# A change to a kernel

A Trainium2 kernel in raw Bass. Each change is traced through the code before it is run; then its result is given, and at the end why.

## The inputs

From the reference program:

~~~python
kernel_name = 'mk_sandwich_d2_jaxref_r8_be8f3e'
~~~

The reference program's inputs, by name, type and shape:

~~~text
L0_attn_x: float32 [4, 1024, 128]
L0_attn_Wqkv: float32 [384, 128]
L0_attn_Wout: float32 [128, 128]
L0_ffn_w_ln1: float32 [128]
L0_ffn_Wq: float32 [128, 1024]
L0_ffn_Wkva: float32 [128, 48]
L0_ffn_Wkvb: float32 [16, 512]
L0_ffn_Wo: float32 [1024, 128]
L0_ffn_w_ln2: float32 [128]
L0_ffn_Wgate: float32 [128, 8]
L0_ffn_expert_bias: float32 [8]
L0_ffn_Wg: float32 [8, 128, 64]
L0_ffn_Wu: float32 [8, 128, 64]
L0_ffn_Wd: float32 [8, 64, 128]
L0_ffn_sWg: float32 [1, 128, 64]
L0_ffn_sWu: float32 [1, 128, 64]
L0_ffn_sWd: float32 [1, 64, 128]
L1_attn_w_qkv: float32 [128, 384]
L1_ffn_U1: float32 [128, 32]
L1_ffn_V1: float32 [32, 512]
L1_ffn_b1: float32 [512]
L1_ffn_U2: float32 [512, 32]
L1_ffn_V2: float32 [32, 128]
L1_ffn_b2: float32 [128]
~~~

## The kernel

This version passes the check below. Parts that the changes do not touch are left out, as marked.

~~~python
from contextlib import ExitStack
import concourse.bass as bass
from concourse import mybir
import numpy as np
P = 128
F32 = mybir.dt.float32
BF16 = mybir.dt.bfloat16
ALU = mybir.AluOpType
ACT = mybir.ActivationFunctionType
AX_X = mybir.AxisListType.X
BATCH, T, C = 4, 1024, 128
TOK = BATCH * T
TILES = TOK // P
CH = 512
CT = CH // P
HALVES = T // CH
# ... lines 17 to 25 left out
BASE = 1
# ... lines 27 to 32 left out
RANK, DFF = 32, 512
# ... lines 34 to 66 left out
def build(nc, ins, consts, out):
    stack = ExitStack()
    with stack:
# ... lines 70 to 72 left out
        def sem(name):
            phase_sems.append(nc.alloc_semaphore(name=name))
            nc.sync.sem_inc(phase_sems[-1], BASE)
            return phase_sems[-1]
# ... lines 77 to 97 left out
        x_res = sb("x_res", [P, TILES, C])
# ... lines 99 to 103 left out
        FOLDED = ("wq_nope", "wkvb_z", "wo_nope")
        TABLES = ("cos_q", "sin_q", "cos_k", "sin_k")
        w_sb = {n: sb("w_" + n, list(a.shape)) for n, a in consts.items() if n not in FOLDED + TABLES}
        wabs = sb("wabs", [C, NQ // 2, 2, LAT, QUAD])
        wout_m = sb("wout_m", [P, 2, C])
        ps = stack.enter_context(nc.psum_tensor("ps", [P, 8, UNIT], F32))
# ... lines 110 to 125 left out
        def work(*shape, dt=F32, parts=P):
            n = int(np.prod(shape))
            words = n if dt == F32 else (n + 1) // 2
            a = area[0:parts, area_at[0]:area_at[0] + words]
            area_at[0] += words
            assert area_at[0] <= 24576
            if dt != F32:
                a = a.bitcast(dt)
            names = "abcde"[:len(shape)]
            if len(shape) > 1:
                a = a.rearrange("p (" + " ".join(names) + ") -> p " + " ".join(names),
                                **{k: v for k, v in zip(names[1:], shape[1:])})
            return a
# ... lines 139 to 145 left out
        with nc.Block() as block:
            @block.sync
            def _(sp):
                sp.dma_start(x_res[:, :, :], ins["x"].rearrange("b (t p) c -> p (b t) c", p=P)).then_inc(ld_w, 16)
                for n, w in w_sb.items():
                    sp.dma_start(w[tuple(slice(None) for _ in w.shape)], consts[n]).then_inc(ld_w, 16)
                sp.wait_ge(ld_w, 16 * (1 + len(w_sb)) + BASE)
# ... lines 153 to 166 left out
            def _(pe):
                pe.wait_ge(ld_w, 16 * (1 + len(w_sb)) + BASE)
# ... lines 169 to 191 left out
        def tiles_of(res, b, u):
            return res[:, bass.ds((b * HALVES + u) * CT, CT), :]
        class Norm:
            def __init__(self, name):
# ... lines 196 to 203 left out
                self.s_out = sem(name + "_out")
            def stats(self, dve, b, u, src):
                dve.wait_ge(self.s_ve, 2 * b + BASE)
                for t in range(CT):
                    i = nc.vector.bn_stats(self.bn[:, u, t, :], src[:, t, :])
                i.then_inc(self.s_bn, 1)
                wait_alone(dve, self.s_bn, 2 * b + u + 1)
                for t in range(CT):
                    i = nc.vector.bn_aggr(self.mv[:, u, t, :], self.bn[:, u, t, :])
                i.then_inc(self.s_mv, 1)
            def inverse(self, pool, b, u):
                wait_alone(pool, self.s_mv, 2 * b + u + 1, (self.s_out, 2 * b))
                nc.gpsimd.tensor_scalar(self.ve[:, u, :], self.mv[:, u, :, 1], EPS, None, ALU.add).then_inc(self.s_ve, 1)
                pool.wait_ge(self.s_ve, 2 * b + u + 1 + BASE)
                nc.gpsimd.tensor_tensor(self.rstd[:, u, :], self.ve[:, u, :], minus_half[:, :], ALU.pow)\
                    .then_inc(self.s_rstd, 1)
            def apply(self, dve, b, u, src, dst):
                dve.wait_ge(self.s_rstd, 2 * b + u + 1 + BASE)
                for t in range(CT):
                    i = nc.vector.tensor_scalar(dst[:, t, :], src[:, t, :], self.mv[:, u, t, 0:1],
                                                self.rstd[:, u, t:t + 1], ALU.subtract, ALU.mult)
                i.then_inc(self.s_out, 1)
        class RootMean:
            def __init__(self, name):
# ... lines 228 to 235 left out
                self.s_out = sem(name + "_out")
            def squares(self, act, b, u, src):
# ... lines 238 to 244 left out
            def inverse(self, pool, b, u):
                wait_alone(pool, self.s_ms, 2 * b + u + 1, (self.s_out, 2 * b))
                nc.gpsimd.tensor_scalar(self.ve[:, u, :], self.ms[:, u, :], EPS, None, ALU.add).then_inc(self.s_ve, 1)
                pool.wait_ge(self.s_ve, 2 * b + u + 1 + BASE)
                nc.gpsimd.tensor_tensor(self.rinv[:, u, :], self.ve[:, u, :], minus_half[:, :], ALU.pow)\
                    .then_inc(self.s_rinv, 1)
            def apply(self, act, b, u, src, dst, dst_free):
                wait_alone(act, self.s_rinv, 2 * b + u + 1, dst_free)
                for t in range(CT):
                    i = nc.scalar.activation(dst[:, t, :], src[:, t, :], ACT.Copy, scale=self.rinv[:, u, t:t + 1])
                i.then_inc(self.s_out, 1)
        def transpose_chunk(bank, src):
# ... lines 257 to 262 stand in the diff
            xn = work(2, CT, C)
            xnT = work(2, CH)
            rest = work(2, 2, CH)
            parts = work(2, 2, 3, CH, dt=BF16)
            v_pad = work(2, CT, HEADS, VW)
            s_pad = sem(name + "_pad")
            s_T = sem(name + "_T")
            s_xT = sem(name + "_xT")
# ... lines 271 to 277 left out
            s_st = [sem(name + f"_st{u}") for u in range(2)]
            with nc.Block() as block:
                @block.vector
                def _(dve):
# ... lines 282 to 284 left out
                    with dve.Fori(0, BATCH) as b:
                        for u in range(2):
                            norm.stats(dve, b, u, tiles_of(x_res, b, u))
                        for u in range(2):
                            dve.wait_ge(s_T, 2 * b + BASE)
                            norm.apply(dve, b, u, tiles_of(x_res, b, u), xn[:, u, :, :])
                        for u in range(2):
# ... lines 292 to 297 left out
                            dve.wait_ge(s_st[u], 16 * 7 * b + BASE)
# ... lines 299 to 312 left out
                def _(pe):
                    with pe.Fori(0, BATCH) as b:
                        for u in range(2):
                            pe.wait_ge(norm.s_out, 2 * b + u + 1 + BASE)
                            pe.wait_ge(s_xT, 2 * b + BASE)
                            transpose_chunk(u, xn[:, u, :, :]).then_inc(s_T, 1)
                        for u in range(2):
                            pe.wait_ge(s_xT, 2 * b + u + 1 + BASE)
# ... lines 321 to 330 left out
                def _(act):
                    with act.Fori(0, BATCH) as b:
                        for u in range(2):
                            act.wait_ge(s_T, 2 * b + u + 1 + BASE)
                            act.wait_ge(s_v, 2 * b + BASE)
                            nc.scalar.activation(xnT[:, u, :], ps[:, u, :], ACT.Copy).then_inc(s_xT, 1)
                        for u in range(2):
                            act.wait_ge(s_st[u], 16 * 7 * b + BASE)
# ... lines 339 to 347 left out
                def _(sp):
                    sp.wait_ge(s_pad, 2 + BASE)
                    with sp.Fori(0, BATCH) as b:
                        for u in range(2):
                            sp.wait_ge(s_vp, 2 * b + u + 1 + BASE)
                            sp.dma_start(
                                v8_d[bass.ds(b * T + u * CH, CH), :].rearrange("(t p) w -> p t w", p=P),
                                v_pad[:, u, :, :, :].rearrange("p t h w -> p t (h w)")).then_inc(s_st[u], 16)
                            sp.wait_ge(s_p3, 4 * b + 2 * u + 2 + BASE)
                            for s, d in enumerate((q8_d, k8_d)):
                                for part in range(3):
                                    sp.dma_start(
                                        d[bass.ds(b * NQ, NQ), :, part, :, :, u * CH:(u + 1) * CH]
                                        .rearrange("n a d h t -> n a (d h) t"),
                                        parts[:, u, s, part, :]).then_inc(s_st[u], 16)
                    for u in range(2):
                        sp.wait_ge(s_st[u], 16 * 7 * BATCH + BASE)
# ... lines 365 to 727 left out
        def finish_heads8(name, wo):
            area_at[0] = 0
            norm = Norm(name + "ln")
# ... lines 731 to 736 left out
            s_T = sem(name + "_T")
# ... lines 738 to 741 left out
            s_y = sem(name + "_y")
            s_yc = sem(name + "_yc")
            s_res = sem(name + "_res")
            s_nr = sem(name + "_nr")
            with nc.Block() as block:
                @block.sync
                def _(sp):
                    with sp.Fori(0, BATCH) as b:
                        for u in range(2):
                            sp.wait_ge(s_T, 4 * 2 * b + BASE)
# ... lines 752 to 755 left out
                def _(pe):
                    pe.sem_inc(s_rd, 0) if False else None
                    with pe.Fori(0, BATCH) as b:
                        for u in range(2):
                            pe.wait_ge(s_ld[u], 16 * (b + 1) + BASE)
                            for t in range(CT):
# ... lines 762 to 765 left out
                                i.then_inc(s_T, 1)
                        if wo is not None:
# ... lines 768 to 771 left out
                            for u in range(2):
# ... lines 773 to 777 left out
                                i.then_inc(s_y, 1)
                @block.scalar
                def _(act):
                    if wo is not None:
                        with act.Fori(0, BATCH) as b:
                            for u in range(2):
                                act.wait_ge(s_T2, 2 * b + u + 1 + BASE)
                                act.wait_ge(s_y, 2 * b + BASE)
                                nc.scalar.activation(onT[:, u, :], ps[:, 2 + u, :], ACT.Copy).then_inc(s_c2, 1)
                            for u in range(2):
                                act.wait_ge(s_y, 2 * b + u + 1 + BASE)
                                act.wait_ge(s_res, 2 * b + BASE)
                                nc.scalar.activation(y[:, u, :, :].rearrange("p a b -> p (a b)"), ps[:, 4 + u, :],
                                                     ACT.Copy).then_inc(s_yc, 1)
# ... lines 792 to 797 left out
                def _(dve):
                    dve.sem_inc(s_on, 2)
                    with dve.Fori(0, BATCH) as b:
                        for u in range(2):
                            if wo is not None:
                                dve.wait_ge(s_T2, 2 * b + BASE)
                            else:
                                dve.wait_ge(norm.s_out, 2 * b + BASE)
                            for t in range(CT):
                                dve.wait_ge(s_T, 8 * b + 4 * u + t + 1 + BASE)
# ... lines 808 to 820 left out
                        for u in range(2):
                            src = (y if wo is not None else on)[:, u, :, :]
                            norm.apply(dve, b, u, src, src)
                            dve.wait_ge(norm.s_out, 2 * b + u + 1 + BASE)
                            nc.vector.tensor_tensor(tiles_of(x_res, b, u), tiles_of(x_res, b, u), src, ALU.add)\
                                .then_inc(s_res, 1)
        def project_latent():
            name = "pl"
            area_at[0] = 0
            norm = Norm(name + "ln")
            rms = RootMean(name + "rm")
            xr = work(2, CT, C)
            xrT = work(2, CH)
            JOBS = 7
# ... lines 835 to 837 left out
            rest = work(JOBS, CH)
# ... lines 839 to 845 left out
            s_T = sem(name + "_T")
            s_xT = sem(name + "_xT")
# ... lines 848 to 857 left out
            s_st = [sem(f"{name}_st{j}") for j in range(JOBS)]
            tab = {True: ("cos_k", "sin_k"), False: ("cos_q", "sin_q")}
            def job(b, u, j):
                return b * 2 * JOBS + u * JOBS + j, (u * JOBS + j) % 2, (MD if j == 6 else P), j not in (4, 5)
            def stores(j):
                return 6 if j == JOBS - 1 else 3
# ... lines 864 to 879 stand in the diff
            with nc.Block() as block:
                @block.vector
                def _(dve):
                    nc.vector.memset(v_pad, 0.0).then_inc(s_pad, 1)
                    dve.wait_ge(s_pad, 1 + BASE)
                    nc.vector.memset(v_pad[:, :, :, LAT:LAT + 1], 1.0).then_inc(s_pad, 1)
                    dve.sem_inc(s_cs, 2)
                    dve.wait_ge(s_tab, 16 * len(TABLES) + BASE)
                    def statistics(b, u):
                        norm.stats(dve, b, u, tiles_of(x_res, b, u))
                    def apply(b, u):
                        dve.wait_ge(rms.s_out, 2 * b + BASE)
                        dve.wait_ge(s_xst[u], 16 * b + BASE)
                        norm.apply(dve, b, u, tiles_of(x_res, b, u), xx[:, u, :, :])
# ... lines 894 to 898 left out
                    def jobs(b, u, ahead):
                        dve.wait_ge(s_v, 2 * b + u + 1 + BASE)
                        dve.wait_ge(s_vst[u], 16 * b + BASE)
                        nc.vector.tensor_copy(v_pad[:, u, :, 0:LAT],
                                              ps[:, 2 + u, 0:CT * LAT].rearrange("p (t r) -> p t r", t=CT))\
                            .then_inc(s_vp, 1)
                        for j in range(JOBS):
                            n, r, rows, rot = job(b, u, j)
                            dve.wait_ge(s_mm, n + 1 + JOBS + BASE)
                            if rot:
                                dve.wait_ge(s_val, n + BASE)
                                cs, sn = tab[j == 6]
                                nc.vector.tensor_tensor(t_cos[0:rows, r, :], ps[0:rows, 4 + 2 * r, :],
                                                        table[cs][:, u * CH:(u + 1) * CH], ALU.mult)
                                nc.vector.tensor_tensor(t_sin[0:rows, r, :], ps[0:rows, 5 + 2 * r, :],
                                                        table[sn][:, u * CH:(u + 1) * CH], ALU.mult)\
                                    .then_inc(s_cs, 1)
                            else:
                                dve.wait_ge(s_r1, n + 1 + BASE)
                                nc.vector.tensor_copy(val[:, j, :], ps[:, 4 + 2 * r, :]).then_inc(s_cs, 1)
# ... lines 919 to 925 stand in the diff
                    run_chunks(dve, jobs, (statistics, apply), drain)
                @block.gpsimd
                def _(pool):
                    pool.sem_inc(rms.s_go, 1)
                    pool.sem_inc(s_val, 1)
                    pool.sem_inc(s_r1, JOBS)
                    def first_rest(b, u, j):
# ... lines 933 to 935 left out
                        nc.gpsimd.tensor_tensor(rest[0:rows, j, :], val[0:rows, j, :],
                                                parts[0:rows, j, 0, :], ALU.subtract).then_inc(s_r1, 1)
                    def jobs(b, u, ahead):
                        for j in range(JOBS):
                            n, r, rows, rot = job(b, u, j)
                            if rot:
                                wait_alone(pool, s_cs, n + 1 + 2, (s_r1, n + 1))
                                nc.gpsimd.tensor_tensor(val[0:rows, j, :], t_cos[0:rows, r, :],
                                                        t_sin[0:rows, r, :], ALU.add).then_inc(s_val, 1)
                            else:
                                pool.wait_ge(s_cs, n + 1 + 2 + BASE)
                                pool.wait_ge(s_val, n + 1 + BASE)
                                pool.sem_inc(s_val, 1)
                            old = behind(u, j, 1)
# ... lines 950 to 956 stand in the diff
                @block.tensor
                def _(pe):
                    pe.sem_inc(s_mm, JOBS)
                    def turn(b, u):
                        pe.wait_ge(rms.s_out, 2 * b + u + 1 + BASE)
                        pe.wait_ge(s_xT, 2 * b + BASE)
                        transpose_chunk(u, xr[:, u, :, :]).then_inc(s_T, 1)
                    def jobs(b, u, ahead):
                        pe.wait_ge(s_xT, 2 * b + u + 1 + BASE)
                        pe.wait_ge(s_vp, 2 * b + BASE)
                        for t in range(CT):
                            i = nc.tensor.matmul(ps[:, 2 + u, t * LAT:(t + 1) * LAT],
                                                 xrT[:, u, t * P:(t + 1) * P], w_sb["wkva"][:, 0:LAT],
                                                 start=True, stop=True)
                        i.then_inc(s_v, 1)
                        for j in range(JOBS):
                            n, r, rows, rot = job(b, u, j)
                            pe.wait_ge(s_cs, n + 1 + BASE)
                            if j < 4:
                                wa, wb = w_sb["wq_rope"][:, j, :], w_sb["wq_rope_sw"][:, j, :]
                            elif j < 6:
                                wa = wabs[:, j - 4, :, :, :].rearrange("p a b c -> p (a b c)")
                            else:
                                wa, wb = w_sb["wkva"][:, :], w_sb["wkva_sw"][:, :]
                            i = nc.tensor.matmul(ps[0:rows, 4 + 2 * r, :], wa, xrT[:, u, :], start=True, stop=True)
                            if rot:
                                i = nc.tensor.matmul(ps[0:rows, 5 + 2 * r, :], wb, xrT[:, u, :],
# ... lines 984 to 990 stand in the diff
                        act.wait_ge(norm.s_out, 2 * b + u + 1 + BASE)
                        rms.squares(act, b, u, xx[:, u, :, :])
                    def apply(b, u):
                        rms.apply(act, b, u, xx[:, u, :, :], xr[:, u, :, :], (s_T, 2 * b))
                    def copy_turned(b, u):
                        act.wait_ge(s_T, 2 * b + u + 1 + BASE)
                        act.wait_ge(s_mm, JOBS * (2 * b + u) + BASE)
                        nc.scalar.activation(xrT[:, u, :], ps[:, u, :], ACT.Copy, scale=w_sb["ln1"][:, 0:1])\
                            .then_inc(s_xT, 1)
                    def second_part(b, u, j):
                        n, r, rows, rot = job(b, u, j)
                        act.wait_ge(s_r1, n + 1 + JOBS + BASE)
                        nc.scalar.activation(parts[0:rows, j, 1, :], rest[0:rows, j, :], ACT.Copy)\
                            .then_inc(s_p2, 1)
                    def jobs(b, u, ahead):
                        for j in range(JOBS):
                            n, r, rows, rot = job(b, u, j)
                            act.wait_ge(s_val, n + 2 + BASE)
                            act.wait_ge(s_st[j], 16 * stores(j) * (2 * b + u) + BASE)
                            nc.scalar.activation(parts[0:rows, j, 0, :], val[0:rows, j, :], ACT.Copy)\
                                .then_inc(s_p1, 1)
# ... lines 1012 to 1018 stand in the diff
                    sp.wait_ge(s_pad, 2 + BASE)
                    sp.sem_inc(s_p3, JOBS)
                    for n in TABLES:
                        sp.dma_start(table[n], consts[n]).then_inc(s_tab, 16)
                    def store_xx(b, u):
                        sp.wait_ge(norm.s_out, 2 * b + u + 1 + BASE)
                        sp.dma_start(xx_d[bass.ds(b * T + u * CH, CH), :].rearrange("(t p) c -> p t c", p=P),
                                     xx[:, u, :, :]).then_inc(s_xst[u], 16)
                    def jobs(b, u, ahead):
                        sp.wait_ge(s_vp, 2 * b + u + 1 + BASE)
                        sp.dma_start(vm_d[bass.ds(b * T + u * CH, CH), :].rearrange("(t p) w -> p t w", p=P),
                                     v_pad[:, u, :, :]).then_inc(s_vst[u], 16)
                        tok = slice(u * CH, (u + 1) * CH)
                        for j in range(JOBS):
                            n, r, rows, rot = job(b, u, j)
                            wait_alone(sp, s_p3, n + 1 + JOBS)
                            if j < 4:
                                for part in range(3):
                                    sp.dma_start(qm_d[bass.ds(b * NQ + j, 1), part, LAT:MD, :, tok]
                                                 .rearrange("n r h t -> (n r h) t"),
                                                 parts[:, j, part, :]).then_inc(s_st[j], 16)
                            elif j < 6:
                                for part in range(3):
                                    sp.dma_start(qm_d[bass.ds(b * NQ + 2 * (j - 4), 2), part, 0:LAT, :, tok]
                                                 .rearrange("n r h t -> n (r h) t"),
                                                 parts[:, j, part, :]).then_inc(s_st[j], 16)
                            else:
                                for t in range(6):
                                    sp.dma_start(kterm_d[t // 2][bass.ds(b, 1), (t % 2) * MD:(t % 2 + 1) * MD, tok]
# ... lines 1048 to 1054 stand in the diff
                    for j in range(JOBS):
                        sp.wait_ge(s_st[j], 16 * stores(j) * 2 * BATCH + BASE)
        x2_res = v_buf[:, :, :].rearrange("p a b -> p (a b)").rearrange("p (t c) -> p t c", c=C)
        def finish_latent():
            name = "fl"
            area_at[0] = 0
            oT = work(2, NQ, CH)
            rden = work(2, CT, HEADS)
            on = work(2, CT, 2 * P)
            onT = work(2, 2, CH)
# ... lines 1065 to 1067 left out
            s_T = sem(name + "_T")
# ... lines 1069 to 1072 left out
            s_y = sem(name + "_y")
            s_x2 = sem(name + "_x2")
            with nc.Block() as block:
                @block.sync
                def _(sp):
                    with sp.Fori(0, BATCH) as b:
                        for u in range(2):
                            sp.wait_ge(s_T, 8 * b + BASE)
# ... lines 1081 to 1088 left out
                def _(pe):
                    with pe.Fori(0, BATCH) as b:
                        for u in range(2):
                            pe.wait_ge(s_ld[u], 16 * (b + 1) + BASE)
                            for t in range(CT):
# ... lines 1094 to 1097 left out
                                i.then_inc(s_T, 1)
# ... lines 1099 to 1106 left out
                        for u in range(2):
# ... lines 1108 to 1114 left out
                            i.then_inc(s_y, 1)
                @block.scalar
                def _(act):
                    with act.Fori(0, BATCH) as b:
                        for u in range(2):
                            for half in range(2):
                                act.wait_ge(s_T2, 4 * b + 2 * u + half + 1 + BASE)
                                act.wait_ge(s_y, 2 * b + BASE)
# ... lines 1123 to 1125 left out
                def _(dve):
                    dve.sem_inc(s_on, 2)
                    with dve.Fori(0, BATCH) as b:
                        for u in range(2):
                            dve.wait_ge(s_T2, 4 * b + BASE)
                            for t in range(CT):
                                dve.wait_ge(s_T, 8 * b + 4 * u + t + 1 + BASE)
# ... lines 1133 to 1139 left out
                        for u in range(2):
                            dve.wait_ge(s_y, 2 * b + u + 1 + BASE)
                            dve.wait_ge(s_xx[u], 16 * (b + 1) + BASE)
                            nc.vector.tensor_tensor(
                                tiles_of(x2_res, b, u), ps[:, 6 + u, :].rearrange("p (t c) -> p t c", c=C),
                                xx[:, u, :, :], ALU.add).then_inc(s_x2, 1)
        def experts():
            name = "me"
            area_at[0] = 0
            norm = Norm(name + "ln")
            rms = RootMean(name + "rm")
            GP = PAIRS + 1
# ... lines 1152 to 1161 left out
            hT = work(2, GP, CH)
            ffn = work(2, CT, C)
            s_T = sem(name + "_T")
            s_xT = sem(name + "_xT")
# ... lines 1166 to 1174 left out
            s_h = sem(name + "_h")
# ... lines 1176 to 1178 left out
            s_res = sem(name + "_res")
            GATE = 12
            with nc.Block() as block:
# ... lines 1182 to 1217 left out
                def _(pe):
                    with pe.Fori(0, BATCH) as b:
# ... lines 1220 to 1238 left out
                        for u in range(2):
                            pe.wait_ge(s_cc, 2 * b + u + 1 + BASE)
                            for j in range(GP):
# ... lines 1242 to 1244 left out
                                pe.wait_ge(s_h, n + 1 + BASE)
# ... lines 1246 to 1253 left out
                        for u in range(2):
                            pe.wait_ge(s_hc, PAIRS * (2 * b + u + 1) + BASE)
                            pe.wait_ge(s_h, GP * (2 * b + u + 1) + 2 + BASE)
# ... lines 1257 to 1264 left out
                def _(dve):
                    dve.sem_inc(s_h, 2)
                    def gate(b, u):
                        c = [GATE * (2 * b + u)]
                        def step(i):
                            i.then_inc(s_g, 1)
                            c[0] = c[0] + 1
                            dve.wait_ge(s_g, c[0] + BASE)
# ... lines 1273 to 1300 left out
                        nc.vector.tensor_reduce(red[:, u, :], comb[:, u, :, :], AX_X, ALU.add).then_inc(s_gs, 1)
# ... lines 1302 to 1307 left out
                    with dve.Fori(0, BATCH) as b:
# ... lines 1309 to 1311 left out
                        for u in range(2):
                            dve.wait_ge(s_z, 2 * b + BASE)
                            for j in range(GP):
# ... lines 1315 to 1318 left out
                                nc.vector.tensor_tensor(hT[0:rows, u, j, :], ps[0:rows, 4 + r, :],
                                                        silu[0:rows, r, :], ALU.mult).then_inc(s_h, 1)
                                if j < PAIRS:
                                    dve.wait_ge(s_h, n + 1 + 2 + BASE)
# ... lines 1323 to 1325 left out
                        for u in range(2):
                            dve.wait_ge(s_z, 2 * b + u + 1 + BASE)
                            dve.wait_ge(s_res, 2 * b + BASE)
                            nc.vector.tensor_tensor(ffn[:, u, :, :],
                                                    ps[:, 6 + u, :].rearrange("p (t c) -> p t c", c=C),
                                                    tiles_of(x2_res, b, u), ALU.add).then_inc(s_ff, 1)
                            dve.wait_ge(s_ff, 2 * b + u + 1 + BASE)
                            norm.stats(dve, b, u, ffn[:, u, :, :])
                        for u in range(2):
                            norm.apply(dve, b, u, ffn[:, u, :, :], ffn[:, u, :, :])
                            dve.wait_ge(norm.s_out, 2 * b + u + 1 + BASE)
                            nc.vector.tensor_tensor(tiles_of(x_res, b, u), tiles_of(x_res, b, u), ffn[:, u, :, :],
                                                    ALU.add).then_inc(s_res, 1)
        def low_rank_ffn():
            name = "lf"
            area_at[0] = 0
# ... lines 1342 to 1460 stand in the diff
        project_heads8("p0", w_sb["wq0"][:, :], w_sb["wk0"][:, :], w_sb["wv0"][:, :])
        end_phase()
        attention("a0", 8.0 ** -0.5, latent=False, has_max=False, clip=True)
        end_phase()
        finish_heads8("f0", w_sb["wout0"][:, :])
# ... lines 1466 to 1482 left out
def lay_out(inputs):
# ... lines 1484 to 1486 left out
    w0, w1 = a["L0_attn_Wqkv"].T, a["L1_attn_w_qkv"]
# ... lines 1488 to 1500 left out
    wkvb = a["L0_ffn_Wkvb"].reshape(LAT, HEADS, 32)
    z = np.zeros((32, HEADS, P), f)
    for h in range(HEADS):
        z[:, h, (h % 8) * LAT:(h % 8 + 1) * LAT] = wkvb[:, h].T
    c["wkvb_z"] = z
    c["wo_nope"] = a["L0_ffn_Wo"].reshape(HEADS, 64, C)[:, 0:32].transpose(1, 0, 2)
    c["ln1"] = a["L0_ffn_w_ln1"].reshape(C, 1)
    c["ln2"] = a["L0_ffn_w_ln2"].reshape(C, 1)
    c["wgate"] = a["L0_ffn_Wgate"]
    c["bias"] = np.broadcast_to(a["L0_ffn_expert_bias"], (P, EXPERTS))
    c["wg"] = np.concatenate([a["L0_ffn_Wg"], a["L0_ffn_sWg"]]).transpose(1, 0, 2).reshape(C, -1)
    c["wu"] = np.concatenate([a["L0_ffn_Wu"], a["L0_ffn_sWu"]]).transpose(1, 0, 2).reshape(C, -1)
# ... lines 1513 to 1520 stand in the diff
    cos, sin = np.repeat(np.cos(ang), 2, 0), np.repeat(np.sin(ang), 2, 0)
    sin[0::2] = -sin[0::2]
    c["cos_q"], c["sin_q"] = np.repeat(cos, QUAD, 0), np.repeat(sin, QUAD, 0)
    c["cos_k"] = np.concatenate([np.ones((LAT, T), f), cos])
    c["sin_k"] = np.concatenate([np.zeros((LAT, T), f), sin])
    e = np.arange(EXPERTS)
    c["earlier"] = np.broadcast_to((e[None, :] < e[:, None]).astype(f).reshape(-1), (P, EXPERTS * EXPERTS))
    c["spread"] = np.repeat(np.eye(EXPERTS, dtype=f), INNER, axis=1)
    return {k: np.ascontiguousarray(v) for k, v in c.items()}
def kernel(**inputs):
# ... lines 1531 to 1536 left out
    for n, v in lay_out(inputs).items():
        arrays["in_" + n] = v
        consts[n] = nc.dram_tensor("in_" + n, v.shape, F32, kind="ExternalInput").ap()
# ... lines 1540 to 1542 left out
~~~

## The check

Each version is built for the chip and then run in the instruction-level simulator with its race detector on. The run must end, and the outputs must be finite and agree with the reference within bounds. A version can fail by a data race, a semaphore race, a deadlock, NaN or inf, wrong values, a read of memory that it has not written, or a refusal by the build. The simulator fills memory that was never written with NaN and refuses most reads of bytes that still belong to an earlier tile. The race detector takes semaphore waits and drains, with what follows from them, as order. Queue order serves between TensorE's matmuls and transposes, except in the row-tile case below; on another engine it does not order a compute instruction's write after an earlier compute instruction's read, whatever the distance. It also counts as data races, when nothing orders them, two engines on one PSUM bank and 32-partition quadrant, reads included; two matmuls from different row tiles of one tiling mode into one bank and quadrant; and two Pool instructions in which different Q7 cores both read or both write the same 16 partitions, the cores being counted from each operand's start partition. A wait on an engine's compute instruction covers its earlier compute instructions. Most reads of SBUF or PSUM bytes last written under another tensor's name are refused, padding included.

## Change 1, to the kernel above

~~~diff
--- before.py
+++ after.py
@@ -257,6 +257,18 @@
             for t in range(CT):
                 i = nc.tensor.transpose(ps[:, bank, t * P:(t + 1) * P], src[:, t, :], identity[:, :])
             return i
+        def run_chunks(eng, body, front=(), rest=None):
+            for step in front:
+                step(0, 0)
+            with eng.Fori(0, BATCH - 1) as b:
+                body(b, 0, (b, 1))
+                body(b, 1, (b + 1, 0))
+                if rest is not None:
+                    rest(b)
+            body(BATCH - 1, 0, (BATCH - 1, 1))
+            body(BATCH - 1, 1, None)
+            if rest is not None:
+                rest(BATCH - 1)
         def project_heads8(name, wq, wk, wv):
             area_at[0] = 0
             norm = Norm(name + "ln")
@@ -864,16 +876,6 @@
             def behind(u, j, d):
                 at = u * JOBS + j - d
                 return divmod(at, JOBS) if 0 <= at < 2 * JOBS else None
-            def run_chunks(eng, jobs, front, rest):
-                for step in front:
-                    step(0, 0)
-                with eng.Fori(0, BATCH - 1) as b:
-                    jobs(b, 0, (b, 1))
-                    jobs(b, 1, (b + 1, 0))
-                    rest(b)
-                jobs(BATCH - 1, 0, (BATCH - 1, 1))
-                jobs(BATCH - 1, 1, None)
-                rest(BATCH - 1)
             def step_ahead(j, ahead, at):
                 if ahead is not None and j in at:
                     at[j](*ahead)
@@ -919,7 +921,7 @@
                             old = behind(u, j, 3)
                             if old is not None:
                                 third_part(b, *old)
-                            step_ahead(j, ahead, {0: statistics, 2: apply})
+                            step_ahead(j, ahead, {0: statistics, 1: apply})
                     def drain(b):
                         for d in (3, 2, 1):
                             third_part(b, 1, JOBS - d)
@@ -950,7 +952,7 @@
                             if old is not None:
                                 first_rest(b, *old)
                             step_ahead(j, ahead, {0: lambda b, u: norm.inverse(pool, b, u),
-                                                  3: lambda b, u: rms.inverse(pool, b, u)})
+                                                  2: lambda b, u: rms.inverse(pool, b, u)})
                     run_chunks(pool, jobs, (lambda b, u: norm.inverse(pool, b, u),
                                             lambda b, u: rms.inverse(pool, b, u)),
                                lambda b: first_rest(b, 1, JOBS - 1))
@@ -984,7 +986,7 @@
                                                      start=True, stop=True)
                             i.then_inc(s_mm, 1)
                             step_ahead(j, ahead, {5: turn})
-                    run_chunks(pe, jobs, (turn,), lambda b: None)
+                    run_chunks(pe, jobs, (turn,))
                 @block.scalar
                 def _(act):
                     def squares(b, u):
@@ -1012,7 +1014,7 @@
                             old = behind(u, j, 1)
                             if old is not None:
                                 second_part(b, *old)
-                            step_ahead(j, ahead, {2: squares, 4: apply, 5: copy_turned})
+                            step_ahead(j, ahead, {1: squares, 3: apply, 5: copy_turned})
                     run_chunks(act, jobs, (squares, apply, copy_turned), lambda b: second_part(b, 1, JOBS - 1))
                 @block.sync
                 def _(sp):
@@ -1048,7 +1050,7 @@
                                                  .rearrange("n r t -> (n r) t"),
                                                  parts[0:MD, j, KTERM[t], :]).then_inc(s_st[j], 16)
                             step_ahead(j, ahead, {0: store_xx})
-                    run_chunks(sp, jobs, (store_xx,), lambda b: None)
+                    run_chunks(sp, jobs, (store_xx,))
                     for u in range(2):
                         sp.wait_ge(s_vst[u], 16 * BATCH + BASE)
                         sp.wait_ge(s_xst[u], 16 * BATCH + BASE)
@@ -1342,119 +1344,113 @@
             norm = Norm(name + "a")
             norm2 = Norm(name + "b")
             FB = DFF // P
+            w1 = work(DFF)
+            w2 = work(FB, C)
             xn = work(2, CT, C)
             xnT = work(2, CH)
-            pT = work(2, CH)
             hT = work(2, FB, CH)
-            qT = work(2, CH)
             y = work(2, CT, C)
+            h_bank0, y_bank0 = 2, 6
             s_T = sem(name + "_T")
             s_xT = sem(name + "_xT")
-            s_p = sem(name + "_p")
-            s_pc = sem(name + "_pc")
             s_h = sem(name + "_h")
             s_gl = sem(name + "_gl")
-            s_q = sem(name + "_q")
-            s_qc = sem(name + "_qc")
             s_y = sem(name + "_y")
             s_yb = sem(name + "_yb")
             s_res = sem(name + "_res")
             s_st = [sem(f"{name}_st{u}") for u in range(2)]
+            s_fold = sem(name + "_fold")
+            s_w = sem(name + "_w")
             with nc.Block() as block:
                 @block.vector
                 def _(dve):
-                    with dve.Fori(0, BATCH) as b:
-                        for u in range(2):
-                            norm.stats(dve, b, u, tiles_of(x_res, b, u))
-                        for u in range(2):
-                            dve.wait_ge(s_T, 2 * b + BASE)
-                            norm.apply(dve, b, u, tiles_of(x_res, b, u), xn[:, u, :, :])
-                        for u in range(2):
-                            dve.wait_ge(s_p, 2 * b + u + 1 + BASE)
-                            dve.wait_ge(s_h, 2 * FB * b + BASE)
-                            nc.vector.tensor_copy(pT[0:RANK, u, :], ps[0:RANK, 2, :]).then_inc(s_pc, 1)
-                        for u in range(2):
-                            dve.wait_ge(s_q, 2 * b + u + 1 + BASE)
-                            dve.wait_ge(s_y, 2 * b + BASE)
-                            nc.vector.tensor_copy(qT[0:RANK, u, :], ps[0:RANK, 5, :]).then_inc(s_qc, 1)
-                        for u in range(2):
-                            dve.wait_ge(s_y, 2 * b + u + 1 + BASE)
-                            dve.wait_ge(s_res, 2 * b + BASE)
-                            nc.vector.tensor_tensor(y[:, u, :, :],
-                                                    ps[:, 6 + u, :].rearrange("p (t c) -> p t c", c=C),
-                                                    w_sb["b2"][:, :].unsqueeze(1).to_broadcast([P, CT, C]), ALU.add)\
-                                .then_inc(s_yb, 1)
-                            dve.wait_ge(s_yb, 2 * b + u + 1 + BASE)
-                            norm2.stats(dve, b, u, y[:, u, :, :])
-                        for u in range(2):
-                            norm2.apply(dve, b, u, y[:, u, :, :], y[:, u, :, :])
-                            dve.wait_ge(norm2.s_out, 2 * b + u + 1 + BASE)
-                            nc.vector.tensor_tensor(tiles_of(x_res, b, u), tiles_of(x_res, b, u), y[:, u, :, :],
-                                                    ALU.add).then_inc(s_res, 1)
+                    dve.sem_inc(s_yb, 2)
+                    dve.wait_ge(s_fold, 1 + BASE)
+                    nc.vector.tensor_copy(w1, ps[:, h_bank0, :])
+                    nc.vector.tensor_copy(w2.rearrange("p f c -> p (f c)"), ps[:, h_bank0 + 1, :]).then_inc(s_w, 1)
+                    def front(b, u):
+                        norm.stats(dve, b, u, tiles_of(x_res, b, u))
+                        dve.wait_ge(s_T, 2 * b + BASE)
+                        norm.apply(dve, b, u, tiles_of(x_res, b, u), xn[:, u, :, :])
+                    def body(b, u, ahead):
+                        if not isinstance(b, int):
+                            front(b + 1, u)
+                        dve.wait_ge(s_y, 2 * b + u + 3 + BASE)
+                        dve.wait_ge(s_res, 2 * b + BASE)
+                        nc.vector.tensor_tensor(y[:, u, :, :],
+                                                ps[:, y_bank0 + u, :].rearrange("p (t c) -> p t c", c=C),
+                                                w_sb["b2"][:, :].unsqueeze(1).to_broadcast([P, CT, C]), ALU.add)\
+                            .then_inc(s_yb, 1)
+                        dve.wait_ge(s_yb, 2 * b + u + 3 + BASE)
+                        norm2.stats(dve, b, u, y[:, u, :, :])
+                        norm2.apply(dve, b, u, y[:, u, :, :], y[:, u, :, :])
+                        dve.wait_ge(norm2.s_out, 2 * b + u + 1 + BASE)
+                        nc.vector.tensor_tensor(tiles_of(x_res, b, u), tiles_of(x_res, b, u), y[:, u, :, :],
+                                                ALU.add).then_inc(s_res, 1)
+                    run_chunks(dve, body, (front, lambda b, u: front(0, 1)))
                 @block.gpsimd
                 def _(pool):
-                    with pool.Fori(0, BATCH) as b:
-                        for u in range(2):
-                            norm.inverse(pool, b, u)
-                        for u in range(2):
-                            norm2.inverse(pool, b, u)
+                    def body(b, u, ahead):
+                        if not isinstance(b, int):
+                            norm.inverse(pool, b + 1, u)
+                        norm2.inverse(pool, b, u)
+                    run_chunks(pool, body, (lambda b, u: norm.inverse(pool, 0, 0),
+                                            lambda b, u: norm.inverse(pool, 0, 1)))
                 @block.tensor
                 def _(pe):
-                    with pe.Fori(0, BATCH) as b:
-                        for u in range(2):
-                            pe.wait_ge(norm.s_out, 2 * b + u + 1 + BASE)
-                            pe.wait_ge(s_xT, 2 * b + BASE)
-                            transpose_chunk(u, xn[:, u, :, :]).then_inc(s_T, 1)
-                        for u in range(2):
-                            pe.wait_ge(s_xT, 2 * b + u + 1 + BASE)
-                            pe.wait_ge(s_pc, 2 * b + u + BASE)
-                            nc.tensor.matmul(ps[0:RANK, 2, :], w_sb["u1"][:, :], xnT[:, u, :], start=True, stop=True)\
-                                .then_inc(s_p, 1)
-                        for u in range(2):
-                            pe.wait_ge(s_pc, 2 * b + u + 1 + BASE)
+                    pe.sem_inc(s_h, FB + 1)
+                    pe.sem_inc(s_y, 2)
+                    nc.tensor.matmul(ps[:, h_bank0, :], w_sb["u1t"][:, :], w_sb["v1"][:, :], start=True, stop=True)
+                    for f in range(FB):
+                        i = nc.tensor.matmul(ps[:, h_bank0 + 1, f * C:(f + 1) * C], w_sb["u2t"][:, f * P:(f + 1) * P],
+                                             w_sb["v2"][:, :], start=True, stop=True)
+                    i.then_inc(s_fold, 1)
+                    def turn(b, u):
+                        pe.wait_ge(norm.s_out, 2 * b + u + 1 + BASE)
+                        pe.wait_ge(s_xT, 2 * b + BASE)
+                        transpose_chunk(u, xn[:, u, :, :]).then_inc(s_T, 1)
+                    def body(b, u, ahead):
+                        pe.wait_ge(s_xT, 2 * b + u + 1 + BASE)
+                        for f in range(FB):
+                            pe.wait_ge(s_gl, FB * (2 * b + u) + f + 1 + BASE)
+                            nc.tensor.matmul(ps[:, h_bank0 + f, :], w1[:, f * P:(f + 1) * P], xnT[:, u, :],
+                                             start=True, stop=True).then_inc(s_h, 1)
+                        if ahead is not None:
+                            turn(*ahead)
+                        pe.wait_ge(s_yb, 2 * b + u + 1 + BASE)
+                        pe.wait_ge(s_gl, FB * (2 * b + u + 2) + BASE)
+                        for t in range(CT):
                             for f in range(FB):
-                                n = 2 * FB * b + FB * u + f
-                                pe.wait_ge(s_gl, n + 1 + BASE)
-                                nc.tensor.matmul(ps[:, 3 + f % 2, :], w_sb["v1"][:, f * P:(f + 1) * P],
-                                                 pT[0:RANK, u, :], start=True, stop=True).then_inc(s_h, 1)
-                        for u in range(2):
-                            pe.wait_ge(s_qc, 2 * b + u + BASE)
-                            pe.wait_ge(s_gl, FB * (2 * b + u + 1) + 2 + BASE)
-                            for f in range(FB):
-                                i = nc.tensor.matmul(ps[0:RANK, 5, :], w_sb["u2"][:, f, :], hT[:, u, f, :],
+                                i = nc.tensor.matmul(ps[:, y_bank0 + u, t * P:(t + 1) * P],
+                                                     hT[:, u, f, t * P:(t + 1) * P], w2[:, f, :],
                                                      start=(f == 0), stop=(f == FB - 1))
-                            i.then_inc(s_q, 1)
-                        for u in range(2):
-                            pe.wait_ge(s_qc, 2 * b + u + 1 + BASE)
-                            pe.wait_ge(s_yb, 2 * b + BASE)
-                            for t in range(CT):
-                                i = nc.tensor.matmul(ps[:, 6 + u, t * P:(t + 1) * P],
-                                                     qT[0:RANK, u, t * P:(t + 1) * P], w_sb["v2"][:, :],
-                                                     start=True, stop=True)
-                            i.then_inc(s_y, 1)
+                        i.then_inc(s_y, 1)
+                    pe.wait_ge(s_w, 1 + BASE)
+                    run_chunks(pe, body, (turn,))
                 @block.scalar
                 def _(act):
-                    act.sem_inc(s_gl, 2)
-                    with act.Fori(0, BATCH) as b:
-                        for u in range(2):
-                            act.wait_ge(s_T, 2 * b + u + 1 + BASE)
-                            act.wait_ge(s_p, 2 * b + BASE)
-                            nc.scalar.activation(xnT[:, u, :], ps[:, u, :], ACT.Copy).then_inc(s_xT, 1)
-                        for u in range(2):
-                            act.wait_ge(s_q, 2 * b + BASE)
-                            for f in range(FB):
-                                n = 2 * FB * b + FB * u + f
-                                act.wait_ge(s_h, n + 1 + BASE)
-                                nc.scalar.activation(hT[:, u, f, :], ps[:, 3 + f % 2, :], ACT.Gelu_apprx_tanh,
-                                                     bias=w_sb["b1"][:, f:f + 1]).then_inc(s_gl, 1)
+                    act.sem_inc(s_gl, FB)
+                    def copy_turned(b, u):
+                        act.wait_ge(s_T, 2 * b + u + 1 + BASE)
+                        act.wait_ge(s_h, FB * (2 * b + u) + 1 + BASE)
+                        nc.scalar.activation(xnT[:, u, :], ps[:, u, :], ACT.Copy).then_inc(s_xT, 1)
+                    def body(b, u, ahead):
+                        act.wait_ge(s_y, 2 * b + u + 1 + BASE)
+                        for f in range(FB):
+                            act.wait_ge(s_h, FB * (2 * b + u + 1) + f + 2 + BASE)
+                            nc.scalar.activation(hT[:, u, f, :], ps[:, h_bank0 + f, :], ACT.Gelu_apprx_tanh,
+                                                 bias=w_sb["b1"][:, f:f + 1]).then_inc(s_gl, 1)
+                        if ahead is not None:
+                            copy_turned(*ahead)
+                    run_chunks(act, body, (copy_turned,))
                 @block.sync
                 def _(sp):
-                    with sp.Fori(0, BATCH) as b:
-                        for u in range(2):
-                            sp.wait_ge(s_res, 2 * b + u + 1 + BASE)
-                            sp.dma_start(out.rearrange("b (t p) c -> p (b t) c", p=P)
-                                         [:, bass.ds((b * HALVES + u) * CT, CT), :],
-                                         tiles_of(x_res, b, u)).then_inc(s_st[u], 16)
+                    def body(b, u, ahead):
+                        sp.wait_ge(s_res, 2 * b + u + 1 + BASE)
+                        sp.dma_start(out.rearrange("b (t p) c -> p (b t) c", p=P)
+                                     [:, bass.ds((b * HALVES + u) * CT, CT), :],
+                                     tiles_of(x_res, b, u)).then_inc(s_st[u], 16)
+                    run_chunks(sp, body)
                     for u in range(2):
                         sp.wait_ge(s_st[u], 16 * BATCH + BASE)
         end_phase()
@@ -1513,8 +1509,7 @@
     wd = np.concatenate([a["L0_ffn_Wd"], a["L0_ffn_sWd"]]).reshape(-1, C)
     wd = np.concatenate([wd, np.zeros((INNER, C), f)])
     c["wd"] = wd.reshape(PAIRS + 1, P, C).transpose(1, 0, 2)
-    c["u1"], c["v1"], c["v2"] = a["L1_ffn_U1"], a["L1_ffn_V1"], a["L1_ffn_V2"]
-    c["u2"] = a["L1_ffn_U2"].reshape(DFF // P, P, RANK).transpose(1, 0, 2)
+    c["u1t"], c["v1"], c["u2t"], c["v2"] = a["L1_ffn_U1"].T, a["L1_ffn_V1"], a["L1_ffn_U2"].T, a["L1_ffn_V2"]
     c["b1"] = a["L1_ffn_b1"].reshape(DFF // P, P).T
     c["b2"] = np.broadcast_to(a["L1_ffn_b2"], (P, C))
     ang = np.outer(np.arange(T, dtype=f), f(1.0) / f(100000.0) ** (np.arange(0, 32, 2, dtype=f) / f(32))).T
~~~

### Trace

1. Hunks in order.
 - `run_chunks` becomes a builder-level helper with `front=()` and `rest=None`; the copy inside `project_latent` goes.
 - `project_latent`: DVE `apply` moves from job 2 to 1, Pool `rms.inverse` from 3 to 2, ACT `squares` from 2 to 1 and `apply` from 4 to 3. PE and SP drop the empty rest. Touches `xx`, `xr`, `rms.*`, `norm.*`.
 - `low_rank_ffn`: new `w1`, `w2`, `s_fold`, `s_w`. `pT`, `qT`, `s_p`, `s_pc`, `s_q`, `s_qc` go. Banks: 0-1 turns, 2-5 hidden, 6-7 result. All five engine programs are rewritten over units k = 2b+u.
 - `lay_out`: `u1t` [32,128] and `u2t` [32,512] replace `u1` and `u2`.

2. Helper. The body order is (0,0),(0,1),...,(2,1) in the loop, then (3,0),(3,1) with integers. Latent callers pass `drain` or a lambda fourth, and PE/SP take `rest=None`, which emits nothing, as `lambda b: None` did. Same schedule.

3. Latent: can the earlier steps deadlock? Take a middle unit. DVE job 0 runs `statistics`; Pool after its job 0 runs `norm.inverse`, needing that `s_mv`. DVE `apply` after job 1 needs `s_rstd`, which Pool gives without needing DVE job 1. ACT at job 1 first runs `second_part` of job 0, needing Pool's `first_rest` at Pool job 1; that needs `s_cs` of job 1, issued before DVE's `apply`. ACT `squares` then needs `norm.s_out` from that `apply`. Pool at job 2 needs DVE job 2 (after `apply`), ACT's first part of job 1 (before `squares`), then `s_ms`. ACT at job 3 needs `s_val` of job 3, which Pool gives after `rms.inverse`. No edge points backward.

4. Latent: is `xx` or `xr` overwritten too early? DVE waits `rms.s_out, 2 * b` and `s_xst[u], 16 * b`. For ahead (b+1,0) the store of (b,0) was issued during unit (b-1,1), and `rms.apply(b,1)` came at ACT job 3 of unit (b,0). Both are earlier and waited for by count. `xr` is held by `(s_T, 2 * b)`; `turn(b,1)` sits at PE job 5 of unit (b,0). Closed. The body of `squares` is left out; its own waits are unseen.

5. Fold shapes. `ps[:, 2, :]` gets u1t[32,128].T @ v1[32,512] = [128,512], one full bank. Bank 3 gets four [128,128] blocks u2t slice.T @ v2[32,128]. Operands start at partition 0 with K=32. Each block has `start=True`; the Trainium skill's PSUM page says this clears bits over the bank, not data, so earlier finished blocks stay. The result equals U1·V1 and U2·V2, and the removed code only had copies between the factors. Legal and algebraically equal.

6. Who writes `w1` and `w2` before they are read? DVE waits `s_fold, 1 + BASE`, set by the last fold matmul and covering the earlier ones. It copies banks 2 and 3, the second copy incrementing `s_w`. PE waits `s_w, 1 + BASE` before `run_chunks`. That also keeps the K=128 matmuls off banks 2 and 3 while DVE reads. Closed. New work space is 512+512+1024+1024+4096+1024 = 8192 words before the small norm buffers, under 24576. Weight columns grow by (128-32)+(512-128) = 480 words, 1920 bytes; the full SBUF total cannot be formed.

7. First trips. DVE: `front(0,0)`, `front(0,1)`; `s_T` needs 0 beyond BASE. Pool gives `inverse(0,0)`, `(0,1)`. PE `turn(0,0)`, real `s_T`=1. ACT `copy_turned(0,0)`: `s_h` needs 1, preset 5; fine. PE unit 0: `s_xT`≥1, `s_gl`≥f+1 with preset 4, giving `s_h` 6..9. ACT waits 4+f+2 = 6..9: exact. PE `turn(0,1)` needs `norm.s_out`≥2, already given by the fronts. ACT's gelus bring `s_gl` to 8; PE waits 4·2 = 8, writes bank 6, `s_y` becomes 3. DVE `front(1,0)` needs `s_T`≥2, met, then waits `s_y`≥3: exact.

8. Middle, b=1. PE body(1,0) turns (1,1), needing `front(1,1)`, which DVE ran at body(0,1) after `res(0,0)`; that needs only y(0,0). PE body(1,1) turns (2,0), needing `front(2,0)` from DVE body(1,0), which needs `s_T`≥4: the turns of (1,0) and (1,1), issued in PE body(0,1) and (1,0). Pool's `inverse(2,0)` needs `s_out`≥4, given by `front(1,1)`. Pool order inverse(b+1,u), then norm2 matches DVE. No cycle.

9. Last trip, b=3: an integer, so no front and no `norm.inverse`; the fronts covered b=0,1 to 3. Body (3,1) has `ahead` None: no turn or copy. PE needs `s_xT`≥8; the copy of (3,1) was at ACT body(3,0). SP ends with 16·4 per `s_st[u]`, four stores each. Closed.

10. Reuse by unit k.
 - Hidden bank f: overwrite needs real gelu 4(k-1)+f+1; with preset 4 it is 4k+f+1, the waited value.
 - `hT[:,u]`: needs result k-2 done, real k-1, plus 2 = k+1; ACT waits `2 * b + u + 1`. Right.
 - `xnT[:,u]`: needs real h 4(k-1), plus 5 = 4k+1. Right.
 - Result bank 6+u: needs real `s_yb` k-1, plus 2 = k+1. Right.
 - Turn banks: `s_xT`≥2b covers the copy from the same bank.
 - `xn[:,u]`: `s_T`≥2b covers both turns of b-1.

11. DVE against itself. Is `y` overwritten while its last add reads it? `s_res, 2 * b` covers both adds of b-1. `norm2.stats` waits `s_yb` 2b+u+3 (preset 2), exact. In-place `norm2.apply` waits `s_rstd`, which follows `s_mv`, hence the statistics. The `x_res` add follows `norm2.s_out`, a later instruction than `norm.apply(b,u)`, covering that read. `bn` is reused after `s_ve` 2b, and `mv` after `s_bn`, which covers the previous apply. Closed.

12. Accumulation in bank 6+u: t is outside and f inside, so one group is open at a time and a start at the next t only clears bits of finished columns. DVE reads after the last matmul. Presets come from the engine that later increments the same semaphore, once and before them, so no second source can meet a wait.

13. Weighing. No fault was found. The riskiest access is PE's rewrite of hidden bank 2+f one unit later, against ACT's gelu read; `pe.wait_ge(s_gl, FB * (2 * b + u) + f + 1 + BASE)` closes it with the preset of FB. Residual risk is the unseen SBUF total (+1920 bytes) and the hidden `squares`. The forecast is that the version passes.

Verdict before the run: it passes the check (chance of passing: 86 in 100).

### Result

The version passed the check.

## Why change 1 passed

A near version failed with a semaphore race:

~~~text
SemaphoreRace: Activation (I-25544) waits for semaphore $114 lf_h >= 7, which can be met by SP (I-24986) (incremented it to 6), PE (I-25359) (incremented it to 7) and also by SP (I-24986) (incremented it to 6), PE (I-25359) (incremented it to 7), PE (I-25363) (incremented it to 8), PE (I-25367) (incremented it to 9), PE (I-25371) (incremented it to 10): on hardware the wait may pass after either.
~~~

From that version to this one:

~~~diff
--- before.py
+++ after.py
@@ -1352,6 +1352,4 @@
             y = work(2, CT, C)
             h_bank0, y_bank0 = 2, 6
-            s_fold = sem(name + "_fold")
-            s_w = sem(name + "_w")
             s_T = sem(name + "_T")
             s_xT = sem(name + "_xT")
@@ -1362,4 +1360,6 @@
             s_res = sem(name + "_res")
             s_st = [sem(f"{name}_st{u}") for u in range(2)]
+            s_fold = sem(name + "_fold")
+            s_w = sem(name + "_w")
             with nc.Block() as block:
                 @block.vector
~~~

The weakest point is the first use of `lf_h`, which has two sources. `sem(name)` makes SP add `BASE`, and `pe.sem_inc(s_h, FB + 1)` adds 5. The message shows SP bringing it to 6, so SP's 1 landed after PE's 5, with nothing ordering them.

The passing version orders SP's 1 before every hidden matmul. `pe.wait_ge(s_w, 1 + BASE)` needs 2: one from SP, one from DVE. With `s_w = sem(name + "_w")` allocated last, SP's increment of `s_w` comes after its increment of `s_h`. Passing that wait therefore implies both.

In the near version `s_w` was allocated before `s_h`, so the wait said nothing about SP's later increment. The `s_gl` waits of the first three matmuls are 2, 3 and 4, which ACT's preset of 4 meets alone. ACT's first gelu wait is 4 + 0 + 2 + 1 = 7. It could be met by 5 + 1 + one matmul, or likely by 5 + two matmuls with SP's 1 still missing. The message names that wait, SP and PE.

The deciding rule, that an increment which a wait did not count, and which could stand in for one it counted, must be ordered after the wait or after the increments it counted, lies behind the message. The allocation order is in the code. The likely second combination is inferred; `end_phase` is left out.

On a chip. No chip run of this version is shown, and a pass in the simulator leaves that open.

The trace in hindsight. The forecast was right, and steps 6 to 11 correctly close the data hazards and the deadlock doubt; their counts recompute.

Step 12 is false: "so no second source can meet a wait". SP is a second source of every semaphore through `nc.sync.sem_inc(phase_sems[-1], BASE)`, and `lf_h` reached 6 as PE's 5 plus SP's 1. What keeps it safe is `s_w` being allocated last together with `pe.wait_ge(s_w, 1 + BASE)`. Step 6 quoted that wait only for the folded weights and banks, so the nearest real risk went unclosed.

The pass settles the unseen SBUF total and the hidden `squares` for this check. Step 4 rested partly on that left-out body.

To carry over. When a phase presets a semaphore on one engine while SP adds the base value, check that, where SP's increment could stand in for one that a wait counts, the wait can leave SP's increment uncounted only where that increment is ordered after the wait or after the increments it counted. Here an exact wait on a semaphore whose base increment SP issues later precedes the counted increments and so puts SP's increment first; moving an allocation can remove that order.
